# A change to a kernel

A Trainium2 kernel in raw Bass. Each change is traced through the code before it is run; then its result is given, and at the end why.

## The inputs

The reference program's inputs, by name, type and shape:

~~~text
x: float32 [16, 96, 128, 128]
L0_conv_conv0_w: float32 [32, 32, 3, 3]
L0_conv_conv0_b: float32 [32]
L0_conv_conv05_w: float32 [64, 64, 1, 1]
L0_conv_conv05_b: float32 [64]
L0_conv_conv1_w: float32 [64, 64, 1, 1]
L0_conv_conv1_b: float32 [64]
L0_conv_conv2_w: float32 [96, 96, 3, 3]
L0_conv_conv2_b: float32 [96]
L0_conv_alpha_w1: float32 [8, 32]
L0_conv_alpha_b1: float32 [8]
L0_conv_alpha_w2: float32 [1, 8]
L0_conv_alpha_b2: float32 [1]
L0_conv_gfreq_w1: float32 [8, 32]
L0_conv_gfreq_b1: float32 [8]
L0_conv_gfreq_w2: float32 [128, 8]
L0_conv_gfreq_b2: float32 [128]
L0_conv_gsp_w1: float32 [8, 32]
L0_conv_gsp_b1: float32 [8]
L0_conv_gsp_w2: float32 [64, 8]
L0_conv_gsp_b2: float32 [64]
L0_conv_gfft_w1: float32 [8, 32]
L0_conv_gfft_b1: float32 [8]
L0_conv_gfft_w2: float32 [128, 8]
L0_conv_gfft_b2: float32 [128]
~~~

## The kernel

This version passes the check below. Parts that the changes do not touch are left out, as marked.

~~~python
from contextlib import ExitStack
import numpy as np
import concourse.bass as bass
from concourse import mybir
F32 = mybir.dt.float32
F32R = mybir.dt.float32r
ALU = mybir.AluOpType
ACT = mybir.ActivationFunctionType
N = 128
C = 96
G = C // 3
ROWS = 4
S = N // ROWS
PX = ROWS * N
HW = N * N
NP = 5
EPS = 1e-5
TWO_PI = 6.283185
ROUND = 12582912.0
CHUNK = 4096
PIECE = 512
LAG = 2
GROUP = 4
RING = GROUP * ROWS + 2
SHIFTS = ((0, 0), (0, 1), (0, 2), (1, 0))
CORNERS = (((0, 0), (0, 1, 2, 3)), ((2, 0), (0, 1, 2)), ((1, 1), (0, 1)))
assert S == G and S % GROUP == 0
def eigenvectors():
# ... lines 29 to 36 left out
    P = np.zeros((N, N))
# ... lines 38 to 46 left out
    CS = P @ shifted @ P.T
# ... lines 48 to 54 left out
    E = np.zeros((N, N + 1))
# ... lines 56 to 59 left out
def constants():
    f32 = np.float32
    E = eigenvectors().astype(np.float64)
    n = np.arange(N)
    odd = n % 2 == 1
    hil = np.where(odd, 2 / N / np.tan(np.pi * np.where(odd, n, 1) / N), 0.0)
    HT = hil[(n[None, :] - n[:, None]) % N]
# ... lines 67 to 70 left out
    ones = E.sum(1)
# ... lines 72 to 79 left out
    for k, src in enumerate((0, G, 2 * G)):
# ... lines 81 to 89 left out
def build(nc, x, out, cs):
    NS = x.shape[0]
    x_rows = x.rearrange("n c h w -> n c (h w)")
    x_img = x[:, G:C].rearrange("n (t c) h w -> n c h t w", t=2)
    x_mix = x_rows[:, G:C].rearrange("n (t c) f -> n c t f", t=2)
    out_rows = out.rearrange("n c h w -> n c (h w)")
    scr = nc.dram_tensor("planes", (2, 2, C, HW), F32, kind="Internal").ap()
    scr_y = scr[:, 0, 0:2 * G].rearrange("b (t c) (h w) -> b c h t w", t=2, w=N)
    scr_h = scr[:, 1, 0:3 * G].rearrange("b (t c) (h w) -> b c h t w", t=3, w=N)
    scr_k = scr[:, 0, 2 * G:2 * G + NP].rearrange("b k (h w) -> b h k w", w=N)
    with ExitStack() as ctx:
        def sb(name, shape, dt=F32):
            return ctx.enter_context(nc.sbuf_tensor(name, shape, dt))
        def sem(name):
            return ctx.enter_context(nc.semaphore(name))
        mats = sb("mats", [N, 5, N])
        ET, EYE, HT, FLIP = (mats[:, k, :] for k in range(4))
# ... lines 107 to 112 left out
        b2c = sb("b2c", [C, 1])
# ... lines 114 to 126 left out
        cur_freq = sb("cur_freq", [N, 2 * G])
        cur_fft = sb("cur_fft", [N, G])
# ... lines 129 to 132 left out
        xhi, xlo = sb("xhi", [N, N], F32R), sb("xlo", [N, N], F32R)
        thi, tlo = sb("thi", [N, 2, N], F32R), sb("tlo", [N, 2, N], F32R)
        prow = sb("prow", [2, 2, 3, N])
        pimg = sb("pimg", [N, 4, N])
        arena = sb("arena", [N, 10400])
        at = [0]
        def carve(*dims):
            size = int(np.prod(dims))
            a = arena[:, at[0]:at[0] + size]
            at[0] += size
            assert at[0] <= 10400
            names = " ".join("abc"[:len(dims)])
            if len(dims) == 1:
                return a
            sizes = {k: d for k, d in zip("abc", dims)}
            return a.rearrange(f"p ({names}) -> p {names}", **sizes)
        chunk = [carve(CHUNK) for _ in range(2)]
        at[0] = 0
# ... lines 151 to 155 left out
        ones = carve(N)
# ... lines 157 to 167 left out
        brow = carve(2 * G)
        setup_end = at[0]
        at[0] = 0
        raw = [carve(2, N) for _ in range(2)]
        mixin = [carve(2, PX) for _ in range(2)]
        x0raw = [carve(2, N) for _ in range(2)]
        xres = [carve(PX) for _ in range(2)]
        x0 = carve(2, N + 2)
        htsb = carve(2, N)
        ysb, hsb = carve(2, N), carve(3, N)
        sq = carve(2, PX)
        mixed = carve(PX)
        ost = carve(PX)
        at[0] = 0
        stats = sb("stats", [C, HW // PIECE, 6])
        mv = sb("mv", [C, NS, 2])
        mv1 = sb("mv1", [C, 2])
        banks = [ctx.enter_context(nc.psum_tensor(f"bank{i}", [N, 512], F32)) for i in range(8)]
        ps_c2 = banks[0:2]
        ps_mix, ps_c0, ps_t, ps_y, ps_ht, ps_h = banks[2:8]
# ... lines 188 to 202 left out
        ones_out = sem("ones_out")
        border = sem("border")
        raw_in = [sem(f"raw_in{i}") for i in range(2)]
        mix_in = [sem(f"mix_in{i}") for i in range(2)]
        x0_in = [sem(f"x0_in{i}") for i in range(2)]
        res_in = [sem(f"res_in{i}") for i in range(2)]
        y_out, h_out, px_out, pl_out = sem("y_out"), sem("h_out"), sem("px_out"), sem("pl_out")
        xs_sb, t_ps, th_sb, tl_sb = sem("xs_sb"), sem("t_ps"), sem("th_sb"), sem("tl_sb")
        xh_sb = sem("xh_sb")
        ht_ps, ht_sb = sem("ht_ps"), sem("ht_sb")
        y_ps, y_sb = sem("y_ps"), sem("y_sb")
        h_ps, h_sb = sem("h_ps"), sem("h_sb")
        x0_sb, c0_ps, c0_sb = sem("x0_sb"), sem("c0_ps"), sem("c0_sb")
        mix_ps, sq_sb, sum_sb = sem("mix_ps"), sem("sq_sb"), sem("sum_sb")
# ... lines 217 to 220 left out
        c2_ps, px_sb = sem("c2_ps"), sem("px_sb")
        tab_sb, el_sb, g_ps = sem("tab_sb"), sem("el_sb"), sem("g_ps")
        gh_sb, gl_sb = sem("gh_sb"), sem("gl_sb")
        row_ps, row_sb, pl_ps, pl_sb = sem("row_ps"), sem("row_sb"), sem("pl_ps"), sem("pl_sb")
        back_sb = sem("back_sb")
        credited = sem("credited")
        turns = sem("turns")
        credits = [(s, 1) for s in (t_ps, th_sb, tl_sb, xs_sb, xh_sb, ht_ps, ht_sb, y_ps, y_sb, h_ps, h_sb, x0_sb, c0_ps,
                                    c0_sb, mix_ps, sq_sb, sum_sb, abs_sb, fft_sb, hi_sb, lo_sb,
                                    shift_sb, twin_sb, border_sb, lo2_sb,
                                    c2_ps, px_sb, tab_sb, el_sb, g_ps, gh_sb, gl_sb, row_ps, row_sb,
                                    pl_ps, pl_sb, back_sb)]
        credits += [(s, 16) for s in (y_out, h_out, px_out, pl_out)]
        def done(item, per=1):
            return (item + 1) * per + per
        def before(item, per=1):
            return item * per + per
        def strips(eng, step):
            for k in range(GROUP):
                step(k, 0, k)
            with eng.Fori(1, S // GROUP - 1) as g:
                for k in range(GROUP):
                    step(g * GROUP + k, g, k)
            for k in range(GROUP):
                step(S - GROUP + k, S // GROUP - 1, k)
        def is_strip(s, which):
            return isinstance(s, int) and s == which
        def uses(image, g, k):
            return image * (S // 2) + (g * 2 + (k // 2 + 1))
        loads = [(mats[:, :, :], cs["c_mats"]), (cols[:, :], cs["c_cols"]),
                 (w0l[:, :, :, :], cs["w0l"]), (b0c[:, :], cs["b0c"]), (b2c[:, :], cs["b2c"]),
                 (b1rows[:, :], cs["b1rows"]), (row0[:, :], cs["c_row0"])]
# ... lines 253 to 257 left out
        NCH = HW // CHUNK
        PER = CHUNK // PIECE
        FC = min(NS, 512 // (2 * G))
        NFC = NS // FC
        WIDTH = (2 * G, 2 * G, G)
        GOBANK = (0, 2, 5)
# ... lines 264 to 269 left out
        def _(sp):
# ... lines 271 to 278 left out
            for dst, src in set_loads:
                sp.dma_start(dst, src).then_inc(setup_in, 16)
            sp.wait_ge(ones_sb, 1)
            for par in range(2):
                sp.dma_start(scr_k[par, :, NP - 1, :], ones).then_inc(ones_out, 16)
            sp.wait_ge(credited, 1)
            def load_raw(m, f, c, slot, first):
                if not first:
                    sp.wait_ge(t_ps, f)
                    sp.wait_ge(ht_ps, f)
                sp.dma_start(raw[slot], x_img[m, c]).then_inc(raw_in[slot], 16)
            def load_planes(par, b, s, slot, first):
                if not first:
                    sp.wait_ge(mix_ps, b)
                sp.dma_start(mixin[slot][G:3 * G],
                             scr[par, :, 0:2 * G, bass.ds(s * PX, PX)].rearrange("t q f -> q t f"))\
                  .then_inc(mix_in[slot], 16)
                sp.dma_start(mixin[slot][3 * G:3 * G + NP, 0, :],
                             scr[par, 0, 2 * G:2 * G + NP, bass.ds(s * PX, PX)])\
                  .then_inc(mix_in[slot], 16)
                sp.dma_start(mixin[slot][3 * G:4 * G, 1, :],
                             scr[par, 1, 2 * G:3 * G, bass.ds(s * PX, PX)])\
                  .then_inc(mix_in[slot], 16)
            def load_strip(n, b, s, slot, first, last):
                if not first:
                    sp.wait_ge(mix_ps, b)
                    sp.wait_ge(x0_sb, b)
                sp.dma_start(mixin[slot][0:G], x_mix[n, :, :, bass.ds(s * PX, PX)])\
                  .then_inc(mix_in[slot], 16)
                for r in range(4):
                    p0 = 1 if first and r == 0 else 0
                    p1 = 1 if last and r == 3 else 2
                    if p1 - p0 == 2:
                        odd = r // 2
                        rows = x[n, 0:G, bass.ds(s * ROWS + (r - 1 - odd), 4), :]\
                            .rearrange("c (p t) w -> c p t w", t=2)[:, :, odd, :]
                    else:
                        rows = x[n, 0:G, bass.ds(s * ROWS + (2 * p0 + r - 1), 1), :]
                    sp.dma_start(x0raw[slot][r * G:(r + 1) * G, p0:p1, :], rows)\
                      .then_inc(x0_in[slot], 16)
            def load_residual(n, b, s, slot, first):
                if not first:
                    sp.wait_ge(px_sb, b)
                sp.dma_start(xres[slot][0:C], x_rows[n, :, bass.ds(s * PX, PX)])\
                  .then_inc(res_in[slot], 16)
            def store_channel(par, f, c):
                sp.wait_ge(y_sb, done(f))
                sp.wait_ge(h_sb, done(f))
                sp.sem_inc(turns, 1)
                sp.dma_start(scr_y[par, c], ysb).then_inc(y_out, 16)
                sp.dma_start(scr_h[par, c], hsb).then_inc(h_out, 16)
            def store_planes(m):
                sp.wait_ge(pl_sb, done(m))
                sp.dma_start(scr_k[m % 2, :, 0:4, :], pimg[:, :, :]).then_inc(pl_out, 16)
            def store_strip(n, b, s):
                sp.wait_ge(px_sb, done(b))
                sp.dma_start(out_rows[n, :, bass.ds(s * PX, PX)], ost[0:C]).then_inc(px_out, 16)
            def sample(n, front, back):
                if back:
                    sp.wait_ge(y_out, done(n * S + (S - 1), 16))
                    sp.wait_ge(h_out, done(n * S + (S - 1), 16))
                    sp.wait_ge(pl_out, done(n, 16))
                    load_planes(n % 2, n * S, 0, 0, True)
                    load_strip(n, n * S, 0, 0, True, False)
                m = n + 1 if back else n
                if front:
                    load_raw(m, m * S, 0, 0, True)
                def step(s, g, k):
                    slot, b = k % 2, n * S + s
                    if not is_strip(s, S - 1):
                        if back:
                            load_planes(n % 2, b + 1, s + 1, 1 - slot, False)
                            load_strip(n, b + 1, s + 1, 1 - slot, False, is_strip(s, S - 2))
                        if front:
                            load_raw(m, m * S + s + 1, s + 1, 1 - slot, False)
                    if back and not is_strip(s, 0):
                        load_residual(n, b - 1, s - 1, 1 - slot, is_strip(s, 1))
                    if front:
                        store_channel(m % 2, m * S + s, s)
                    if back and not (is_strip(s, 0) or is_strip(s, 1)):
                        store_strip(n, b - LAG, s - LAG)
                strips(sp, step)
                if back:
                    load_residual(n, n * S + (S - 1), S - 1, 1, False)
                    for s in range(S - LAG, S):
                        store_strip(n, n * S + s, s)
            store_planes(0)
            sample(0, True, False)
            store_planes(1)
            with sp.Fori(0, NS - 1) as n:
                sample(n, True, True)
                store_planes(n + 2)
            sample(NS - 1, False, True)
            sp.wait_ge(y_out, done(NS * S - 1, 16))
            sp.wait_ge(h_out, done(NS * S - 1, 16))
            sp.wait_ge(pl_out, done(NS, 16))
            sp.wait_ge(px_out, done(NS * S - 1, 16))
        @block.tensor
        def _(pe):
            mm = pe.matmul
# ... lines 379 to 407 left out
            for n in range(NS):
                last = mm(banks[7][2 * G:3 * G, n:n + 1], w_fft[0:C, n, :], bmir[0:C, n:n + 1],
                          start=True, stop=True)
            last.then_inc(sums_ps, 1)
            pe.wait_ge(credited, 1)
            def transforms_in(f, slot, filled):
                pe.wait_ge(xs_sb, done(f))
                pe.wait_ge(tl_sb, before(f))
                mm(ps_t[:, 0:2 * N], xhi[:, :], ghi[:, 1:3, :], start=True, stop=False)
                mm(ps_t[:, 0:2 * N], xhi[:, :], glo[:, 1:3, :], start=False, stop=False)
                mm(ps_t[:, 0:2 * N], xlo[:, :], ghi[:, 1:3, :], start=False, stop=True)\
                    .then_inc(t_ps, 1)
                pe.wait_ge(raw_in[slot], filled * 16)
                pe.wait_ge(ht_sb, before(f))
                pe.transpose(ps_ht[:, 0:N], raw[slot][:, 1, :], EYE)
                pe.transpose(ps_ht[:, N:2 * N], raw[slot][:, 1, :], FLIP).then_inc(ht_ps, 1)
            def transforms_out(f):
                pe.wait_ge(tl_sb, done(f))
                pe.wait_ge(y_sb, before(f))
                for part in range(2):
                    cut = slice(1 - part, 3 - part)
# ... lines 429 to 434 left out
                pe.wait_ge(ht_sb, done(f))
                pe.wait_ge(h_sb, before(f))
                mm(ps_h[:, 0:N], htsb[:, 0, :], HT, start=True, stop=True)
                mm(ps_h[:, 2 * N:3 * N], htsb[:, 1, :], mats[:, 4, :], start=True, stop=True)
                pe.transpose(ps_h[:, N:2 * N], htsb[:, 1, :], FLIP).then_inc(h_ps, 1)
            def mixes(b, slot, filled, first):
                pe.wait_ge(x0_sb, done(b))
                pe.wait_ge(c0_sb, before(b))
                for dw in range(3):
                    for p in range(2):
                        last = mm(ps_c0[p * 2 * G:(p + 1) * 2 * G, 0:N],
                                  cur_w0[:, dw].rearrange("p a b -> p (a b)"),
                                  x0[:, p, dw:dw + N], start=(dw == 0), stop=(dw == 2))
                last.then_inc(c0_ps, 1)
                pe.wait_ge(mix_in[slot], filled * 64)
                pe.wait_ge(sq_sb, before(b))
                pe.wait_ge(fft_sb, before(b))
                mm(ps_mix[2 * G:3 * G, :], cur_fft[:, :], mixin[slot][:, 1, :],
                   start=True, stop=not first)
                last = mm(ps_mix[0:2 * G, :], cur_freq[0:C + NP, :], mixin[slot][0:C + NP, 0, :],
                          start=True, stop=True)
                if first:
                    last = mm(ps_mix[2 * G:3 * G, 0:N], b1rows[:, :], row0[:, :],
                              start=False, stop=True)
                last.then_inc(mix_ps, 1)
# ... lines 460 to 483 left out
            def last_conv(n, s, g, k):
                last_conv_begin(n, s, g, k, tail=True)
                last_conv_end(k)
            def make_g(m):
                pe.wait_ge(el_sb, done(m))
                mm(ps_t[:, 0:2 * N], ET, el[:, :, :], start=True, stop=True).then_inc(g_ps, 1)
                for k, bank in enumerate((ps_y, ps_h)):
                    for j, a in enumerate((0, 2, 1)):
                        last = mm(bank[0:2, j * N:(j + 1) * N], cur_tab[:, 4 * k + a:4 * k + a + 2],
                                  ET, start=True, stop=True)
                last.then_inc(row_ps, 1)
            def make_planes(m):
                pe.wait_ge(row_sb, done(m))
                for k in range(2):
                    last = mm(ps_ht[:, k * 2 * N:(k + 1) * 2 * N], prow[:, k, 0, :],
                              prow[:, k, 1:3, :], start=True, stop=True)
                last.then_inc(pl_ps, 1)
            def sample(n, front, back):
                m = n + 1 if back else n
                if front:
                    pe.wait_ge(gl_sb, done(m))
                if back:
                    pe.wait_ge(back_sb, done(n))
                def step(s, g, k):
                    slot = k % 2
                    conv = back and not (is_strip(s, 0) or is_strip(s, 1))
                    j = (k - LAG) % GROUP
                    if back:
                        mixes(n * S + s, slot, uses(n, g, k), is_strip(s, 0))
                    if front:
                        transforms_in(m * S + s, slot, uses(m, g, k))
                    if conv:
                        last_conv_begin(n, s - LAG, g if k >= LAG else g - 1, j)
                    if front:
                        transforms_out(m * S + s)
                    if conv:
                        last_conv_end(j)
                strips(pe, step)
            make_g(0)
            make_planes(0)
            pe.wait_ge(pl_sb, done(0))
            sample(0, True, False)
            pe.wait_ge(y_sb, done(S - 1))
            pe.wait_ge(h_sb, done(S - 1))
            make_g(1)
            make_planes(1)
            with pe.Fori(0, NS - 1) as n:
                pe.wait_ge(pl_sb, done(n + 1))
                sample(n, True, True)
                last_conv(n, S - 2, S // GROUP - 1, GROUP - 2)
                pe.wait_ge(y_sb, done(n * S + (2 * S - 1)))
                pe.wait_ge(h_sb, done(n * S + (2 * S - 1)))
                make_g(n + 2)
                last_conv(n, S - 1, S // GROUP - 1, GROUP - 1)
# ... lines 538 to 542 left out
        def _(act):
# ... lines 544 to 570 left out
            def sample(n, front, back):
                m = n + 1 if back else n
                if back:
                    act.wait_ge(back_sb, done(n))
                def normalise(s, g, k):
                    b, slot = n * S + s, k % 2
                    first, last = is_strip(s, 0), is_strip(s, S - 1)
                    act.wait_ge(x0_in[slot], uses(n, g, k) * 64)
                    act.wait_ge(c0_ps, before(b))
                    if first or last:
                        for p in range(2):
                            v = 1 if first and p == 0 else 2 if last and p == 1 else 0
                            op = act.activation(x0[:, p, 1:N + 1], x0raw[slot][:, p, :],
                                                ACT.Identity, bias=cur_rb[:, v, 1:2],
                                                scale=cur_rb[:, v, 0:1])
                    else:
                        op = act.activation(x0[:, :, 1:N + 1], x0raw[slot], ACT.Identity,
                                            bias=cur_rb[:, 0, 1:2], scale=cur_rb[:, 0, 0:1])
                    op.then_inc(x0_sb, 1)
                def step(s, g, k):
                    b, f = n * S + s, m * S + s
                    if back:
                        act.wait_ge(mix_ps, done(b))
                        act.wait_ge(sum_sb, before(b))
                        act.activation(sq[G:2 * G, 0, :], ps_mix[0:G, :], ACT.Square)
                        act.activation(sq[G:2 * G, 1, :], ps_mix[G:2 * G, :], ACT.Square)\
                           .then_inc(sq_sb, 1)
                    if front:
                        act.wait_ge(t_ps, done(f))
                        act.wait_ge(y_ps, before(f))
                        act.activation(thi[:, :, :], ps_t[:, 0:2 * N], ACT.Copy).then_inc(th_sb, 1)
                    if back:
                        act.wait_ge(sum_sb, done(b))
                        act.wait_ge(lo_sb, before(b))
                        act.activation(mixed[G:2 * G], sq[G:2 * G, 0, :], ACT.Sqrt)\
                           .then_inc(abs_sb, 1)
                        act.wait_ge(c0_sb, done(b))
                        act.wait_ge(fft_sb, done(b))
                        act.wait_ge(abs_sb, done(b))
                        for v in range(2):
                            op = act.activation(rows(0, C, v, k), strip(mixed[0:C]), ACT.Copy)
                        op.then_inc(hi_sb, 1)
                    if front:
                        act.wait_ge(y_ps, done(f))
                        act.wait_ge(y_out, before(f, 16))
                        act.activation(ysb, ps_y[:, 0:2 * N], ACT.Copy).then_inc(y_sb, 1)
                    if back:
                        if not is_strip(s, S - 1):
                            normalise(s + 1, g if k < GROUP - 1 else g + 1, (k + 1) % GROUP)
                        act.wait_ge(lo2_sb, done(b))
                        src = ring32[0:G, 2, k * ROWS + 1:k * ROWS + 1 + ROWS, :]
                        act.activation(ring[2 * G:3 * G, 2, k * ROWS + 1:k * ROWS + 1 + ROWS, 0:N - 1],
                                       src[:, :, 2:N + 1], ACT.Copy)
                        act.activation(ring[3 * G:4 * G, 2, k * ROWS:k * ROWS + ROWS, 1:N + 1],
                                       src[:, :, 1:N + 1], ACT.Copy).then_inc(shift_sb, 1)
                if back:
                    normalise(0, 0, 0)
                strips(act, step)
# ... lines 629 to 636 left out
        def _(pool):
            pool.memset(ring32, 0.0).then_inc(border, 1)
            pool.wait_ge(credited, 1)
            def sample(n, front, back):
                m = n + 1 if back else n
                def step(s, g, k):
                    slot = k % 2
                    if front:
                        f = m * S + s
                        pool.wait_ge(raw_in[slot], uses(m, g, k) * 16)
                        pool.wait_ge(t_ps, before(f))
                        pool.wait_ge(xs_sb, before(f))
                        if back:
                            pool.wait_ge(sum_sb, before(n * S + s))
                        pool.sem_inc(turns, 1)
                        pool.tensor_copy(xhi[:, :], raw[slot][:, 0, :]).then_inc(xh_sb, 1)
                        pool.wait_ge(xh_sb, done(f))
                        pool.tensor_tensor(xlo[:, :], raw[slot][:, 0, :], xhi[:, :].bitcast(F32),
                                           ALU.subtract).then_inc(xs_sb, 1)
                    if back:
                        b = n * S + s
                        pool.wait_ge(sq_sb, done(b))
                        pool.wait_ge(abs_sb, before(b))
                        if front:
                            pool.wait_ge(xs_sb, done(m * S + s))
                        pool.wait_ge(sum_sb, before(b))
                        pool.tensor_tensor(sq[G:2 * G, 0, :], sq[G:2 * G, 0, :], sq[G:2 * G, 1, :],
                                           ALU.add).then_inc(sum_sb, 1)
                strips(pool, step)
            sample(0, True, False)
            with pool.Fori(0, NS - 1) as n:
                sample(n, True, True)
            sample(NS - 1, False, True)
        @block.vector
        def _(dve):
# ... lines 672 to 796 left out
            def table(m):
                dve.wait_ge(row_ps, before(m))
                cp(cur_tab[:, :], tab[:, m, :]).then_inc(tab_sb, 1)
                dve.wait_ge(tab_sb, done(m))
                dve.wait_ge(g_ps, before(m))
                for j in range(2):
                    op = ts(el[:, j, :], ET, cur_tab[:, 8 + j:9 + j], None, ALU.mult)
                op.then_inc(el_sb, 1)
            def plane_rows(m):
                dve.wait_ge(row_ps, done(m))
                dve.wait_ge(pl_ps, before(m))
                for k, bank in enumerate((ps_y, ps_h)):
                    op = cp(prow[:, k].rearrange("p a b -> p (a b)"), bank[0:2, 0:3 * N])
                op.then_inc(row_sb, 1)
            def planes(m):
                dve.wait_ge(pl_ps, done(m))
                dve.wait_ge(pl_out, before(m, 16))
                cp(pimg[:, :, :].rearrange("p a b -> p (a b)"), ps_ht[:, :]).then_inc(pl_sb, 1)
# ... lines 815 to 829 left out
            def low_g(m):
                dve.wait_ge(gh_sb, done(m))
                tt(glo[:, 1:3, :], ps_t[:, 0:2 * N].rearrange("p (a b) -> p a b", a=2),
                   ghi[:, 1:3, :].bitcast(F32), ALU.subtract)
                stt(glo[:, 0, :], ps_t[:, N:2 * N], -1.0, ghi[:, 0, :].bitcast(F32),
                    ALU.mult, ALU.subtract).then_inc(gl_sb, 1)
            def last_conv(b, slot, filled):
                dve.wait_ge(c2_ps, done(b))
                dve.wait_ge(res_in[slot], filled * 16)
                dve.wait_ge(px_out, before(b, 16))
                stt(ost[0:C], ps_c2[slot][0:C, :], b2c[:, 0:1], xres[slot][0:C],
                    ALU.add, ALU.add).then_inc(px_sb, 1)
            def sample(n, front, back, prepare):
                m = n + 1 if back else n
                def step(s, g, k):
                    b, f, slot = n * S + s, m * S + s, k % 2
                    if back:
                        dve.wait_ge(c0_ps, done(b))
                        dve.wait_ge(hi_sb, before(b))
# ... lines 849 to 874 left out
                        op.then_inc(lo_sb, 1)
                    if front:
                        dve.wait_ge(h_ps, done(f))
                        dve.wait_ge(h_out, before(f, 16))
                        cp(hsb.rearrange("p a b -> p (a b)"), ps_h[:, 0:3 * N]).then_inc(h_sb, 1)
                    if is_strip(s, S - 1) and prepare:
                        table(m + 1)
                    if back and not (is_strip(s, 0) or is_strip(s, 1)):
                        last_conv(b - LAG, slot, uses(n, g, k) - 1)
                    if back:
                        if is_strip(s, 0):
                            dve.sem_inc(twin_sb, 1)
# ... lines 887 to 898 left out
                strips(dve, step)
                if back and prepare:
                    weights(n + 1)
                for s in range(S - LAG, S):
                    if back:
                        last_conv(n * S + s, s % 2, (n + 1) * (S // 2))
                    if s == S - LAG and prepare and back:
                        plane_rows(m + 1)
                if back and prepare:
                    low_g(m + 1)
                    planes(m + 1)
            table(0)
            plane_rows(0)
            low_g(0)
# ... lines 913 to 935 left out
    for k, (name, at) in enumerate((("alpha", G), ("gfreq", G), ("gfft", 2 * G), ("gsp", 0))):
# ... lines 937 to 962 left out
def kernel(**inputs):
# ... lines 964 to 970 left out
    aps = {k: nc.dram_tensor("in_" + k, a.shape, mybir.dt.from_np(a.dtype), kind="ExternalInput").ap()
           for k, a in arrays.items()}
    out = nc.dram_tensor("out", x.shape, mybir.dt.from_np(x.dtype), kind="ExternalOutput").ap()
# ... lines 974 to 978 left out
~~~

## The check

Each version is built for the chip and then run in the instruction-level simulator with its race detector on. The run must end, and the outputs must be finite and agree with the reference within bounds. A version can fail by a data race, a semaphore race, a deadlock, NaN or inf, wrong values, a read of memory that it has not written, or a refusal by the build. The simulator fills memory that was never written with NaN and refuses most reads of bytes that still belong to an earlier tile. The race detector takes semaphore waits and drains, with what follows from them, as order. Queue order serves between TensorE's matmuls and transposes, except in the row-tile case below; on another engine it does not order a compute instruction's write after an earlier compute instruction's read, whatever the distance. It also counts as data races, when nothing orders them, two engines on one PSUM bank and 32-partition quadrant, reads included; two matmuls from different row tiles of one tiling mode into one bank and quadrant; and two Pool instructions in which different Q7 cores both read or both write the same 16 partitions, the cores being counted from each operand's start partition. A wait on an engine's compute instruction covers its earlier compute instructions. Most reads of SBUF or PSUM bytes last written under another tensor's name are refused, padding included.

## Change 1, to the kernel above

~~~diff
--- before.py
+++ after.py
@@ -90,13 +90,13 @@
 def build(nc, x, out, cs):
     NS = x.shape[0]
     x_rows = x.rearrange("n c h w -> n c (h w)")
-    x_img = x[:, G:C].rearrange("n (t c) h w -> n c h t w", t=2)
+    x_img = x[:, G:C].rearrange("n (t c) h w -> n t h c w", t=2)
     x_mix = x_rows[:, G:C].rearrange("n (t c) f -> n c t f", t=2)
     out_rows = out.rearrange("n c h w -> n c (h w)")
-    scr = nc.dram_tensor("planes", (2, 2, C, HW), F32, kind="Internal").ap()
-    scr_y = scr[:, 0, 0:2 * G].rearrange("b (t c) (h w) -> b c h t w", t=2, w=N)
-    scr_h = scr[:, 1, 0:3 * G].rearrange("b (t c) (h w) -> b c h t w", t=3, w=N)
-    scr_k = scr[:, 0, 2 * G:2 * G + NP].rearrange("b k (h w) -> b h k w", w=N)
+    scr = nc.dram_tensor("planes", (2, 5 * G, HW), F32, kind="Internal").ap()
+    scr_img = scr.rearrange("b (t c) (h w) -> b c h t w", t=5, w=N)
+    scr_k = nc.dram_tensor("constant_planes", (2, NP, HW), F32, kind="Internal").ap()
+    scr_k_img = scr_k.rearrange("b k (h w) -> b h k w", w=N)
     with ExitStack() as ctx:
         def sb(name, shape, dt=F32):
             return ctx.enter_context(nc.sbuf_tensor(name, shape, dt))
@@ -134,13 +134,13 @@
         thi, tlo = sb("thi", [N, 2, N], F32R), sb("tlo", [N, 2, N], F32R)
         prow = sb("prow", [2, 2, 3, N])
         pimg = sb("pimg", [N, 4, N])
-        arena = sb("arena", [N, 10400])
+        arena = sb("arena", [N, 16000])
         at = [0]
         def carve(*dims):
             size = int(np.prod(dims))
             a = arena[:, at[0]:at[0] + size]
             at[0] += size
-            assert at[0] <= 10400
+            assert at[0] <= 16000
             names = " ".join("abc"[:len(dims)])
             if len(dims) == 1:
                 return a
@@ -168,16 +168,16 @@
         brow = carve(2 * G)
         setup_end = at[0]
         at[0] = 0
-        raw = [carve(2, N) for _ in range(2)]
-        mixin = [carve(2, PX) for _ in range(2)]
-        x0raw = [carve(2, N) for _ in range(2)]
-        xres = [carve(PX) for _ in range(2)]
+        raw = [carve(2, 2, N) for _ in range(2)]
+        mixin = [carve(2, 2 * PX) for _ in range(2)]
+        x0raw = [carve(4, N) for _ in range(2)]
+        xres = [carve(2 * PX) for _ in range(2)]
+        ost = [carve(2 * PX) for _ in range(2)]
         x0 = carve(2, N + 2)
         htsb = carve(2, N)
-        ysb, hsb = carve(2, N), carve(3, N)
+        planes_sb = [carve(5, N) for _ in range(2)]
         sq = carve(2, PX)
         mixed = carve(PX)
-        ost = carve(PX)
         at[0] = 0
         stats = sb("stats", [C, HW // PIECE, 6])
         mv = sb("mv", [C, NS, 2])
@@ -204,9 +204,10 @@
         border = sem("border")
         raw_in = [sem(f"raw_in{i}") for i in range(2)]
         mix_in = [sem(f"mix_in{i}") for i in range(2)]
+        planes_in = [sem(f"planes_in{i}") for i in range(2)]
         x0_in = [sem(f"x0_in{i}") for i in range(2)]
         res_in = [sem(f"res_in{i}") for i in range(2)]
-        y_out, h_out, px_out, pl_out = sem("y_out"), sem("h_out"), sem("px_out"), sem("pl_out")
+        ch_out, px_out, pl_out = sem("ch_out"), sem("px_out"), sem("pl_out")
         xs_sb, t_ps, th_sb, tl_sb = sem("xs_sb"), sem("t_ps"), sem("th_sb"), sem("tl_sb")
         xh_sb = sem("xh_sb")
         ht_ps, ht_sb = sem("ht_ps"), sem("ht_sb")
@@ -230,11 +231,15 @@
                                     shift_sb, twin_sb, border_sb, lo2_sb,
                                     c2_ps, px_sb, tab_sb, el_sb, g_ps, gh_sb, gl_sb, row_ps, row_sb,
                                     pl_ps, pl_sb, back_sb)]
-        credits += [(s, 16) for s in (y_out, h_out, px_out, pl_out)]
+        credits += [(pl_out, 16)] + [(s, 32) for s in (ch_out, px_out)]
         def done(item, per=1):
             return (item + 1) * per + per
         def before(item, per=1):
             return item * per + per
+        def stored(item):
+            return item * 16 + 48
+        def stored_two_before(item):
+            return item * 16 + 16
         def strips(eng, step):
             for k in range(GROUP):
                 step(k, 0, k)
@@ -245,8 +250,10 @@
                 step(S - GROUP + k, S // GROUP - 1, k)
         def is_strip(s, which):
             return isinstance(s, int) and s == which
-        def uses(image, g, k):
-            return image * (S // 2) + (g * 2 + (k // 2 + 1))
+        def slot_of(k):
+            return k // 2
+        def uses(image, g):
+            return image * (S // GROUP) + (g + 1)
         loads = [(mats[:, :, :], cs["c_mats"]), (cols[:, :], cs["c_cols"]),
                  (w0l[:, :, :, :], cs["w0l"]), (b0c[:, :], cs["b0c"]), (b2c[:, :], cs["b2c"]),
                  (b1rows[:, :], cs["b1rows"]), (row0[:, :], cs["c_row0"])]
@@ -280,99 +287,98 @@
                 sp.dma_start(dst, src).then_inc(setup_in, 16)
             sp.wait_ge(ones_sb, 1)
             for par in range(2):
-                sp.dma_start(scr_k[par, :, NP - 1, :], ones).then_inc(ones_out, 16)
+                sp.dma_start(scr_k_img[par, :, NP - 1, :], ones).then_inc(ones_out, 16)
             sp.wait_ge(credited, 1)
-            def load_raw(m, f, c, slot, first):
+            def load_raw(m, s, slot, first=False):
                 if not first:
-                    sp.wait_ge(t_ps, f)
-                    sp.wait_ge(ht_ps, f)
-                sp.dma_start(raw[slot], x_img[m, c]).then_inc(raw_in[slot], 16)
-            def load_planes(par, b, s, slot, first):
-                if not first:
-                    sp.wait_ge(mix_ps, b)
-                sp.dma_start(mixin[slot][G:3 * G],
-                             scr[par, :, 0:2 * G, bass.ds(s * PX, PX)].rearrange("t q f -> q t f"))\
-                  .then_inc(mix_in[slot], 16)
-                sp.dma_start(mixin[slot][3 * G:3 * G + NP, 0, :],
-                             scr[par, 0, 2 * G:2 * G + NP, bass.ds(s * PX, PX)])\
-                  .then_inc(mix_in[slot], 16)
-                sp.dma_start(mixin[slot][3 * G:4 * G, 1, :],
-                             scr[par, 1, 2 * G:3 * G, bass.ds(s * PX, PX)])\
-                  .then_inc(mix_in[slot], 16)
-            def load_strip(n, b, s, slot, first, last):
-                if not first:
-                    sp.wait_ge(mix_ps, b)
-                    sp.wait_ge(x0_sb, b)
-                sp.dma_start(mixin[slot][0:G], x_mix[n, :, :, bass.ds(s * PX, PX)])\
-                  .then_inc(mix_in[slot], 16)
+                    sp.wait_ge(t_ps, done(m * S + s - 3))
+                    sp.wait_ge(ht_ps, done(m * S + s - 3))
+                for t in range(2):
+                    sp.dma_start(raw[slot][:, t], x_img[m, t, :, bass.ds(s, 2)])\
+                      .then_inc(raw_in[slot], 16)
+            def load_pixels(n, s, slot, first=False, last=False, now=None):
+                if now is not None:
+                    sp.wait_ge(x0_sb, done(now - 1))
+                r0 = s * ROWS
                 for r in range(4):
                     p0 = 1 if first and r == 0 else 0
-                    p1 = 1 if last and r == 3 else 2
-                    if p1 - p0 == 2:
+                    p1 = 3 if last and r == 3 else 4
+                    if p1 - p0 == 4:
                         odd = r // 2
-                        rows = x[n, 0:G, bass.ds(s * ROWS + (r - 1 - odd), 4), :]\
+                        src = x[n, 0:G, bass.ds(r0 + (r - 1 - odd), 8), :]\
                             .rearrange("c (p t) w -> c p t w", t=2)[:, :, odd, :]
                     else:
-                        rows = x[n, 0:G, bass.ds(s * ROWS + (2 * p0 + r - 1), 1), :]
-                    sp.dma_start(x0raw[slot][r * G:(r + 1) * G, p0:p1, :], rows)\
+                        src = x[n, 0:G, bass.ds(r0 + (2 * p0 + r - 2), 6), :]\
+                            .rearrange("c (p t) w -> c p t w", t=2)[:, :, 1, :]
+                    sp.dma_start(x0raw[slot][r * G:(r + 1) * G, p0:p1, :], src)\
                       .then_inc(x0_in[slot], 16)
-            def load_residual(n, b, s, slot, first):
-                if not first:
-                    sp.wait_ge(px_sb, b)
-                sp.dma_start(xres[slot][0:C], x_rows[n, :, bass.ds(s * PX, PX)])\
+                if now is not None:
+                    sp.wait_ge(mix_ps, done(now - 1))
+                sp.dma_start(mixin[slot][0:G], x_mix[n, :, :, bass.ds(s * PX, 2 * PX)])\
+                  .then_inc(mix_in[slot], 16)
+            def load_planes(par, s, slot):
+                px = bass.ds(s * PX, 2 * PX)
+                sp.dma_start(mixin[slot][G:3 * G, 0], scr[par, 0:2 * G, px])\
+                  .then_inc(planes_in[slot], 16)
+                sp.dma_start(mixin[slot][G:4 * G, 1], scr[par, 2 * G:5 * G, px])\
+                  .then_inc(planes_in[slot], 16)
+                sp.dma_start(mixin[slot][3 * G:3 * G + NP, 0, :], scr_k[par, :, px])\
+                  .then_inc(planes_in[slot], 16)
+            def load_residual(n, s, slot):
+                sp.dma_start(xres[slot][0:C], x_rows[n, :, bass.ds(s * PX, 2 * PX)])\
                   .then_inc(res_in[slot], 16)
-            def store_channel(par, f, c):
+            def store_channel(par, f, c, slot):
                 sp.wait_ge(y_sb, done(f))
                 sp.wait_ge(h_sb, done(f))
                 sp.sem_inc(turns, 1)
-                sp.dma_start(scr_y[par, c], ysb).then_inc(y_out, 16)
-                sp.dma_start(scr_h[par, c], hsb).then_inc(h_out, 16)
-            def store_planes(m):
+                sp.dma_start(scr_img[par, c], planes_sb[slot]).then_inc(ch_out, 16)
+            def store_constants(m):
                 sp.wait_ge(pl_sb, done(m))
-                sp.dma_start(scr_k[m % 2, :, 0:4, :], pimg[:, :, :]).then_inc(pl_out, 16)
-            def store_strip(n, b, s):
-                sp.wait_ge(px_sb, done(b))
-                sp.dma_start(out_rows[n, :, bass.ds(s * PX, PX)], ost[0:C]).then_inc(px_out, 16)
+                sp.dma_start(scr_k_img[m % 2, :, 0:4, :], pimg[:, :, :]).then_inc(pl_out, 16)
+            def store_pixels(n, s, slot):
+                sp.wait_ge(px_sb, done(n * S + s + 1))
+                sp.dma_start(out_rows[n, :, bass.ds(s * PX, 2 * PX)], ost[slot][0:C])\
+                  .then_inc(px_out, 16)
             def sample(n, front, back):
-                if back:
-                    sp.wait_ge(y_out, done(n * S + (S - 1), 16))
-                    sp.wait_ge(h_out, done(n * S + (S - 1), 16))
-                    sp.wait_ge(pl_out, done(n, 16))
-                    load_planes(n % 2, n * S, 0, 0, True)
-                    load_strip(n, n * S, 0, 0, True, False)
                 m = n + 1 if back else n
                 if front:
-                    load_raw(m, m * S, 0, 0, True)
+                    load_raw(m, 0, 0, first=True)
+                if back:
+                    sp.wait_ge(ch_out, stored(n * S + (S - 1)))
+                    sp.wait_ge(pl_out, done(n, 16))
+                    load_planes(n % 2, 0, 0)
+                if front:
+                    store_constants(m)
                 def step(s, g, k):
-                    slot, b = k % 2, n * S + s
-                    if not is_strip(s, S - 1):
+                    slot = k // 2
+                    b = n * S + s
+                    if k % 2 == 0:
+                        if not is_strip(s, S - 2):
+                            if back:
+                                load_pixels(n, s + 2, 1 - slot, last=is_strip(s, S - 4), now=b)
+                                load_planes(n % 2, s + 2, 1 - slot)
+                            if front:
+                                load_raw(m, s + 2, 1 - slot)
+                        elif front:
+                            load_pixels(m, 0, 0, first=True, now=b if back else None)
                         if back:
-                            load_planes(n % 2, b + 1, s + 1, 1 - slot, False)
-                            load_strip(n, b + 1, s + 1, 1 - slot, False, is_strip(s, S - 2))
-                        if front:
-                            load_raw(m, m * S + s + 1, s + 1, 1 - slot, False)
-                    if back and not is_strip(s, 0):
-                        load_residual(n, b - 1, s - 1, 1 - slot, is_strip(s, 1))
+                            if not is_strip(s, 0) and not is_strip(s, 2):
+                                sp.wait_ge(px_sb, done(b - 3))
+                            load_residual(n, s, slot)
                     if front:
-                        store_channel(m % 2, m * S + s, s)
-                    if back and not (is_strip(s, 0) or is_strip(s, 1)):
-                        store_strip(n, b - LAG, s - LAG)
+                        store_channel(m % 2, m * S + s, s, k % 2)
+                    if back and k % 2 == 1 and not is_strip(s, 1):
+                        store_pixels(n, s - 3, 1 - slot)
                 strips(sp, step)
                 if back:
-                    load_residual(n, n * S + (S - 1), S - 1, 1, False)
-                    for s in range(S - LAG, S):
-                        store_strip(n, n * S + s, s)
-            store_planes(0)
+                    store_pixels(n, S - 2, 1)
             sample(0, True, False)
-            store_planes(1)
             with sp.Fori(0, NS - 1) as n:
                 sample(n, True, True)
-                store_planes(n + 2)
             sample(NS - 1, False, True)
-            sp.wait_ge(y_out, done(NS * S - 1, 16))
-            sp.wait_ge(h_out, done(NS * S - 1, 16))
-            sp.wait_ge(pl_out, done(NS, 16))
-            sp.wait_ge(px_out, done(NS * S - 1, 16))
+            sp.wait_ge(ch_out, stored(NS * S - 1))
+            sp.wait_ge(pl_out, done(NS - 1, 16))
+            sp.wait_ge(px_out, stored(NS * (S // 2) - 1))
         @block.tensor
         def _(pe):
             mm = pe.matmul
@@ -410,17 +416,22 @@
                           start=True, stop=True)
             last.then_inc(sums_ps, 1)
             pe.wait_ge(credited, 1)
-            def transforms_in(f, slot, filled):
+            def transforms_in(m, s, g, k):
+                f, first, image = m * S + s, is_strip(s, 0), raw[slot_of(k)][:, 1, k % 2, :]
+                if first:
+                    pe.wait_ge(gl_sb, done(m))
                 pe.wait_ge(xs_sb, done(f))
                 pe.wait_ge(tl_sb, before(f))
                 mm(ps_t[:, 0:2 * N], xhi[:, :], ghi[:, 1:3, :], start=True, stop=False)
                 mm(ps_t[:, 0:2 * N], xhi[:, :], glo[:, 1:3, :], start=False, stop=False)
                 mm(ps_t[:, 0:2 * N], xlo[:, :], ghi[:, 1:3, :], start=False, stop=True)\
                     .then_inc(t_ps, 1)
-                pe.wait_ge(raw_in[slot], filled * 16)
+                pe.wait_ge(raw_in[slot_of(k)], uses(m, g) * 32)
                 pe.wait_ge(ht_sb, before(f))
-                pe.transpose(ps_ht[:, 0:N], raw[slot][:, 1, :], EYE)
-                pe.transpose(ps_ht[:, N:2 * N], raw[slot][:, 1, :], FLIP).then_inc(ht_ps, 1)
+                if first:
+                    pe.wait_ge(pl_sb, done(m))
+                pe.transpose(ps_ht[:, 0:N], image, EYE)
+                pe.transpose(ps_ht[:, N:2 * N], image, FLIP).then_inc(ht_ps, 1)
             def transforms_out(f):
                 pe.wait_ge(tl_sb, done(f))
                 pe.wait_ge(y_sb, before(f))
@@ -437,7 +448,11 @@
                 mm(ps_h[:, 0:N], htsb[:, 0, :], HT, start=True, stop=True)
                 mm(ps_h[:, 2 * N:3 * N], htsb[:, 1, :], mats[:, 4, :], start=True, stop=True)
                 pe.transpose(ps_h[:, N:2 * N], htsb[:, 1, :], FLIP).then_inc(h_ps, 1)
-            def mixes(b, slot, filled, first):
+            def mixes(n, s, g, k):
+                b, first, slot = n * S + s, is_strip(s, 0), slot_of(k)
+                px = slice(k % 2 * PX, (k % 2 + 1) * PX)
+                if first:
+                    pe.wait_ge(back_sb, done(n))
                 pe.wait_ge(x0_sb, done(b))
                 pe.wait_ge(c0_sb, before(b))
                 for dw in range(3):
@@ -446,12 +461,13 @@
                                   cur_w0[:, dw].rearrange("p a b -> p (a b)"),
                                   x0[:, p, dw:dw + N], start=(dw == 0), stop=(dw == 2))
                 last.then_inc(c0_ps, 1)
-                pe.wait_ge(mix_in[slot], filled * 64)
+                pe.wait_ge(mix_in[slot], uses(n, g) * 16)
+                pe.wait_ge(planes_in[slot], uses(n, g) * 48)
                 pe.wait_ge(sq_sb, before(b))
                 pe.wait_ge(fft_sb, before(b))
-                mm(ps_mix[2 * G:3 * G, :], cur_fft[:, :], mixin[slot][:, 1, :],
+                mm(ps_mix[2 * G:3 * G, :], cur_fft[:, :], mixin[slot][:, 1, px],
                    start=True, stop=not first)
-                last = mm(ps_mix[0:2 * G, :], cur_freq[0:C + NP, :], mixin[slot][0:C + NP, 0, :],
+                last = mm(ps_mix[0:2 * G, :], cur_freq[0:C + NP, :], mixin[slot][0:C + NP, 0, px],
                           start=True, stop=True)
                 if first:
                     last = mm(ps_mix[2 * G:3 * G, 0:N], b1rows[:, :], row0[:, :],
@@ -500,18 +516,13 @@
                 last.then_inc(pl_ps, 1)
             def sample(n, front, back):
                 m = n + 1 if back else n
-                if front:
-                    pe.wait_ge(gl_sb, done(m))
-                if back:
-                    pe.wait_ge(back_sb, done(n))
                 def step(s, g, k):
-                    slot = k % 2
                     conv = back and not (is_strip(s, 0) or is_strip(s, 1))
                     j = (k - LAG) % GROUP
                     if back:
-                        mixes(n * S + s, slot, uses(n, g, k), is_strip(s, 0))
+                        mixes(n, s, g, k)
                     if front:
-                        transforms_in(m * S + s, slot, uses(m, g, k))
+                        transforms_in(m, s, g, k)
                     if conv:
                         last_conv_begin(n, s - LAG, g if k >= LAG else g - 1, j)
                     if front:
@@ -521,14 +532,12 @@
                 strips(pe, step)
             make_g(0)
             make_planes(0)
-            pe.wait_ge(pl_sb, done(0))
             sample(0, True, False)
             pe.wait_ge(y_sb, done(S - 1))
             pe.wait_ge(h_sb, done(S - 1))
             make_g(1)
             make_planes(1)
             with pe.Fori(0, NS - 1) as n:
-                pe.wait_ge(pl_sb, done(n + 1))
                 sample(n, True, True)
                 last_conv(n, S - 2, S // GROUP - 1, GROUP - 2)
                 pe.wait_ge(y_sb, done(n * S + (2 * S - 1)))
@@ -573,18 +582,18 @@
                 if back:
                     act.wait_ge(back_sb, done(n))
                 def normalise(s, g, k):
-                    b, slot = n * S + s, k % 2
+                    b, src = n * S + s, x0raw[slot_of(k)][:, k % 2 * 2:k % 2 * 2 + 2, :]
                     first, last = is_strip(s, 0), is_strip(s, S - 1)
-                    act.wait_ge(x0_in[slot], uses(n, g, k) * 64)
+                    act.wait_ge(x0_in[slot_of(k)], uses(n, g) * 64)
                     act.wait_ge(c0_ps, before(b))
                     if first or last:
                         for p in range(2):
                             v = 1 if first and p == 0 else 2 if last and p == 1 else 0
-                            op = act.activation(x0[:, p, 1:N + 1], x0raw[slot][:, p, :],
+                            op = act.activation(x0[:, p, 1:N + 1], src[:, p, :],
                                                 ACT.Identity, bias=cur_rb[:, v, 1:2],
                                                 scale=cur_rb[:, v, 0:1])
                     else:
-                        op = act.activation(x0[:, :, 1:N + 1], x0raw[slot], ACT.Identity,
+                        op = act.activation(x0[:, :, 1:N + 1], src, ACT.Identity,
                                             bias=cur_rb[:, 0, 1:2], scale=cur_rb[:, 0, 0:1])
                     op.then_inc(x0_sb, 1)
                 def step(s, g, k):
@@ -612,8 +621,8 @@
                         op.then_inc(hi_sb, 1)
                     if front:
                         act.wait_ge(y_ps, done(f))
-                        act.wait_ge(y_out, before(f, 16))
-                        act.activation(ysb, ps_y[:, 0:2 * N], ACT.Copy).then_inc(y_sb, 1)
+                        act.wait_ge(ch_out, stored_two_before(f))
+                        act.activation(planes_sb[k % 2][:, 0:2, :], ps_y[:, 0:2 * N], ACT.Copy).then_inc(y_sb, 1)
                     if back:
                         if not is_strip(s, S - 1):
                             normalise(s + 1, g if k < GROUP - 1 else g + 1, (k + 1) % GROUP)
@@ -640,18 +649,18 @@
             def sample(n, front, back):
                 m = n + 1 if back else n
                 def step(s, g, k):
-                    slot = k % 2
+                    image = raw[slot_of(k)][:, 0, k % 2, :]
                     if front:
                         f = m * S + s
-                        pool.wait_ge(raw_in[slot], uses(m, g, k) * 16)
+                        pool.wait_ge(raw_in[slot_of(k)], uses(m, g) * 32)
                         pool.wait_ge(t_ps, before(f))
                         pool.wait_ge(xs_sb, before(f))
                         if back:
                             pool.wait_ge(sum_sb, before(n * S + s))
                         pool.sem_inc(turns, 1)
-                        pool.tensor_copy(xhi[:, :], raw[slot][:, 0, :]).then_inc(xh_sb, 1)
+                        pool.tensor_copy(xhi[:, :], image).then_inc(xh_sb, 1)
                         pool.wait_ge(xh_sb, done(f))
-                        pool.tensor_tensor(xlo[:, :], raw[slot][:, 0, :], xhi[:, :].bitcast(F32),
+                        pool.tensor_tensor(xlo[:, :], image, xhi[:, :].bitcast(F32),
                                            ALU.subtract).then_inc(xs_sb, 1)
                     if back:
                         b = n * S + s
@@ -833,16 +842,18 @@
                    ghi[:, 1:3, :].bitcast(F32), ALU.subtract)
                 stt(glo[:, 0, :], ps_t[:, N:2 * N], -1.0, ghi[:, 0, :].bitcast(F32),
                     ALU.mult, ALU.subtract).then_inc(gl_sb, 1)
-            def last_conv(b, slot, filled):
+            def last_conv(n, s, g, k):
+                b, slot, half = n * S + s, slot_of(k), slice(k % 2 * PX, (k % 2 + 1) * PX)
                 dve.wait_ge(c2_ps, done(b))
-                dve.wait_ge(res_in[slot], filled * 16)
-                dve.wait_ge(px_out, before(b, 16))
-                stt(ost[0:C], ps_c2[slot][0:C, :], b2c[:, 0:1], xres[slot][0:C],
+                dve.wait_ge(res_in[slot], uses(n, g) * 16)
+                if k % 2 == 0:
+                    dve.wait_ge(px_out, stored_two_before(n * (S // 2) + (g * 2 + slot)))
+                stt(ost[slot][0:C, half], ps_c2[k % 2][0:C, :], b2c[:, 0:1], xres[slot][0:C, half],
                     ALU.add, ALU.add).then_inc(px_sb, 1)
             def sample(n, front, back, prepare):
                 m = n + 1 if back else n
                 def step(s, g, k):
-                    b, f, slot = n * S + s, m * S + s, k % 2
+                    b, f = n * S + s, m * S + s
                     if back:
                         dve.wait_ge(c0_ps, done(b))
                         dve.wait_ge(hi_sb, before(b))
@@ -875,12 +886,13 @@
                         op.then_inc(lo_sb, 1)
                     if front:
                         dve.wait_ge(h_ps, done(f))
-                        dve.wait_ge(h_out, before(f, 16))
-                        cp(hsb.rearrange("p a b -> p (a b)"), ps_h[:, 0:3 * N]).then_inc(h_sb, 1)
+                        dve.wait_ge(ch_out, stored_two_before(f))
+                        cp(planes_sb[k % 2][:, 2:5, :].rearrange("p a b -> p (a b)"),
+                           ps_h[:, 0:3 * N]).then_inc(h_sb, 1)
                     if is_strip(s, S - 1) and prepare:
                         table(m + 1)
                     if back and not (is_strip(s, 0) or is_strip(s, 1)):
-                        last_conv(b - LAG, slot, uses(n, g, k) - 1)
+                        last_conv(n, s - LAG, g if k >= LAG else g - 1, (k - LAG) % GROUP)
                     if back:
                         if is_strip(s, 0):
                             dve.sem_inc(twin_sb, 1)
@@ -899,13 +911,14 @@
                 strips(dve, step)
                 if back and prepare:
                     weights(n + 1)
-                for s in range(S - LAG, S):
-                    if back:
-                        last_conv(n * S + s, s % 2, (n + 1) * (S // 2))
-                    if s == S - LAG and prepare and back:
-                        plane_rows(m + 1)
+                if back:
+                    last_conv(n, S - 2, S // GROUP - 1, GROUP - 2)
                 if back and prepare:
+                    plane_rows(m + 1)
                     low_g(m + 1)
+                if back:
+                    last_conv(n, S - 1, S // GROUP - 1, GROUP - 1)
+                if back and prepare:
                     planes(m + 1)
             table(0)
             plane_rows(0)
~~~

### Trace

**1. Hunks in order.**
- DRAM: `x_img` becomes `n t h c w`. `scr` becomes `(2, 5*G, HW)`, and `scr_k` becomes a tensor of its own.
- Arena grows to 16000. `raw`, `mixin`, `x0raw` and `xres` hold strip pairs. `ost` has two slots, and `planes_sb` (two slots) replaces `ysb` and `hsb`.
- Semaphores: `planes_in` is added. `ch_out` replaces `y_out` and `h_out`. `ch_out` and `px_out` get 32 credits. `stored`, `stored_two_before` and `slot_of` are new, and `uses` counts pairs.
- SP: loads run per pair, one store per channel, output stores per pair, and `store_constants` moves to the sample start.
- PE: the `gl_sb`, `pl_sb` and `back_sb` waits move into `transforms_in` and `mixes`, and pixel halves are sliced.
- ACT, Pool: half-slot operands, and `ch_out` waits on ACT.
- DVE: `last_conv` per half, `hsb` becomes `planes_sb[k % 2][:, 2:5, :]`, and the sample end is reordered.

**2. Arena space.** In floats: `raw` 1024, `mixin` 4096, `x0raw` 1024, `xres` 2048, `ost` 2048, `x0` 260, `htsb` 256, `planes_sb` 1280, `sq` 1024, `mixed` 512. The sum is 13572, below 16000. Growth is 22400 bytes per partition; the total over all tensors cannot be formed from the printed lines.

**3. Do the new DRAM planes map as before?** `scr_img[par, c]` is [h, 5, w] and takes `planes_sb[slot]`, [128, 5, 128]. Plane t of channel c lands at row t*32+c. `mixin[slot][G:3 * G, 0]` takes rows 0 to 63 (the y planes), and `mixin[slot][G:4 * G, 1]` takes rows 64 to 159 (the h planes). `scr_k[par, :, px]` fills partitions 96 to 100. `x_mix` fills partitions 0 to 31 of both halves. Every partition read by `mixes` has a writer.

**4. Are the x0 rows right and inside the image?** Position p, group r needs row r0+2p+r-1.
- General branch, r=2: start r0, odd member, so r0+1+2p. Correct.
- First pair, r=0, p0=1: six rows from 0, odd members 1, 3, 5. Correct.
- Last pair, r0=120, r=3: six rows from 121, odd members 122, 124, 126. Correct.

The omitted row 3 on partitions 96 to 127 of slot 1 was filled by earlier pairs. The omitted row 0 on partitions 0 to 31 of slot 0 sits at arena offset 5120, inside `chunk[1]` (4096 to 8191); the line that fills the chunk is left out, as is the masking `cur_rb` line.

**5. Load counts and slot reuse.**
- Slots: strips 0,1 use slot 0 and strips 2,3 use slot 1, with eight fills per slot and image; `uses(n, g)` is n*8+g+1. Multipliers: `raw_in` 32 (two DMAs), `x0_in` 64 (four), `mix_in` 16 (one), `planes_in` 48 (three). All agree.
- Trip s=2: `load_pixels` fills slot 0 with strips 4,5 after `x0_sb` and `mix_ps` reach `done(b - 1)`, strip 1, the last reader.
- Trip s=26 loads strips 28,29 after strip 25.
- Trip s=30 loads the next image into slot 0 after strip 29.
- `load_raw(m, s + 2, ...)` waits for `done(m * S + s - 1)` on `t_ps` and `ht_ps`. `t_ps` follows `xs_sb`, so Pool has finished too.

Each fill is issued only after the earlier fill of its semaphore was waited for and consumed, so these waits have one set of increments.

**6. Residuals.** At s=4, `sp.wait_ge(px_sb, done(b - 3))` covers strip 1, the last reader of slot 0. At s=0 and s=2 the skipped waits are covered by the previous image's `store_pixels` waits at s=31 and after the strips.

**7. Can the moved waits deadlock?**
- SP at s=4 blocks on `px_sb` for strip 1, produced in DVE step 3. That step needs channel stores up to 1 and strips loaded at SP step 2 or earlier, so it advances.
- At a sample end, DVE runs `last_conv(S-2)`, `plane_rows`, `low_g`, `last_conv(S-1)`, `planes`. PE issues `make_g(n + 2)` before its last convolution, and `el_sb` comes from `table` at strip 31.
- The `gh_sb` producer is in `copy_g`, left out; the PE tail after `last_conv(n, S - 1, ...)` is also left out.
- `store_constants(m)` follows `load_planes`, so `mixes` of strip 0 does not depend on it, and `pl_out` at `done(n, 16)` counts exactly n+1 stores issued.

No cycle shows in the printed lines.

**8. Do the moved PE waits leave PSUM uncovered?** `ps_t` is first written in `transforms_in`, after `gl_sb`, and `ps_ht` after `pl_sb`. `mixes` writes `ps_c0` and `ps_mix`, which the generator work does not use.

**9. Channel stores: can `ch_out` tell which store finished?** Credit is 32 and each store adds 16. ACT and DVE wait for `stored_two_before(f)` = 16f+16, meant as "stores 0 to f-2 have landed".
- f=0: 16, and f=1: 32. Credits alone meet both.
- f=2: 48. Store 0 must have landed, since it reads `planes_sb[0]`, about to be overwritten.

Which stores can be in flight then? `store_channel` waits only for `y_sb` and `h_sb` at `done(f)`, then issues. For f=1 these follow ACT and DVE waits at 32, which say nothing about store 0. So SP may issue store 1 while store 0 is unfinished, and both increment `ch_out`. The value 48 can be reached by store 1's increments, or by a mixture of both.

**10. Does the queue close it?** Both stores leave from SP. The Trainium skill's page "DMA: Bandwidth & Descriptors" says completion is not FIFO per issuing engine, and that two in-flight DMAs sharing one semaphore can satisfy a count before the earlier has landed; it calls for one semaphore per in-flight slot. `sp.sem_inc(turns, 1)` waits for nothing. No SP wait on `ch_out` stands between stores within a sample. The middle trip f=10, threshold 176, repeats it with stores 8 and 9. The wait has no unique set of increments.

**11. The thresholds on `px_out`.** DVE waits for `stored_two_before(pair)`. At pair 2 the threshold is 48; `store_pixels` waits only for `px_sb`, and pair 1's DVE wait was met by credit. `ch_out`'s case appears already in the front-only sample.

**12. Whole-count waits.** `stored(n * S + (S - 1))` and the final `stored(NS * (S // 2) - 1)` ask for every increment issued so far, so those are unambiguous.

**13. Weighing.** Mapping, slots, counts and progress close on the printed lines. What remains is the shared `ch_out` semaphore with two stores in flight, met at f=2 of the first sample. A consequent overwrite of `planes_sb` under an unfinished store would be a data race, but it follows from the ambiguous wait, which exists by construction on every run. The forecast is a semaphore race on `ch_out`. The remaining doubt is whether the check treats same-queue DMA completions as ordered.

Verdict before the run: it fails with a semaphore race (chance of passing: 17 in 100).

### Result

The version failed with a semaphore race.

~~~text
SemaphoreRace: Activation (I-2936) waits for semaphore $143 ch_out >= 48, which can be met by SP (I-129) (incremented it to 48) and also by SP (I-133) (incremented it to 64): on hardware the wait may pass after either.
~~~

## Trying a fix

Step 9: I-2936 is ACT's wait at f=2, threshold 48; I-129 is store 0, taking the credit 32 to 48, and I-133 is store 1, taking it to 64. Step 11 looks at the same kind of threshold on `px_out`. Each slot needs its own semaphore.

~~~diff
--- before.py
+++ after.py
@@ -208,5 +208,7 @@
         x0_in = [sem(f"x0_in{i}") for i in range(2)]
         res_in = [sem(f"res_in{i}") for i in range(2)]
-        ch_out, px_out, pl_out = sem("ch_out"), sem("px_out"), sem("pl_out")
+        ch_out = [sem(f"ch_out{i}") for i in range(2)]
+        px_out = [sem(f"px_out{i}") for i in range(2)]
+        pl_out = sem("pl_out")
         xs_sb, t_ps, th_sb, tl_sb = sem("xs_sb"), sem("t_ps"), sem("th_sb"), sem("tl_sb")
         xh_sb = sem("xh_sb")
@@ -232,13 +234,11 @@
                                     c2_ps, px_sb, tab_sb, el_sb, g_ps, gh_sb, gl_sb, row_ps, row_sb,
                                     pl_ps, pl_sb, back_sb)]
-        credits += [(pl_out, 16)] + [(s, 32) for s in (ch_out, px_out)]
+        credits += [(s, 16) for s in (pl_out, *ch_out, *px_out)]
         def done(item, per=1):
             return (item + 1) * per + per
         def before(item, per=1):
             return item * per + per
-        def stored(item):
-            return item * 16 + 48
-        def stored_two_before(item):
-            return item * 16 + 16
+        def channel_uses(image, g, k):
+            return image * (S // 2) + (g * 2 + k // 2)
         def strips(eng, step):
             for k in range(GROUP):
@@ -332,5 +332,5 @@
                 sp.wait_ge(h_sb, done(f))
                 sp.sem_inc(turns, 1)
-                sp.dma_start(scr_img[par, c], planes_sb[slot]).then_inc(ch_out, 16)
+                sp.dma_start(scr_img[par, c], planes_sb[slot]).then_inc(ch_out[slot], 16)
             def store_constants(m):
                 sp.wait_ge(pl_sb, done(m))
@@ -339,5 +339,5 @@
                 sp.wait_ge(px_sb, done(n * S + s + 1))
                 sp.dma_start(out_rows[n, :, bass.ds(s * PX, 2 * PX)], ost[slot][0:C])\
-                  .then_inc(px_out, 16)
+                  .then_inc(px_out[slot], 16)
             def sample(n, front, back):
                 m = n + 1 if back else n
@@ -345,5 +345,6 @@
                     load_raw(m, 0, 0, first=True)
                 if back:
-                    sp.wait_ge(ch_out, stored(n * S + (S - 1)))
+                    for i in range(2):
+                        sp.wait_ge(ch_out[i], before((n + 1) * (S // 2), 16))
                     sp.wait_ge(pl_out, done(n, 16))
                     load_planes(n % 2, 0, 0)
@@ -377,7 +378,9 @@
                 sample(n, True, True)
             sample(NS - 1, False, True)
-            sp.wait_ge(ch_out, stored(NS * S - 1))
+            for i in range(2):
+                sp.wait_ge(ch_out[i], before(NS * (S // 2), 16))
             sp.wait_ge(pl_out, done(NS - 1, 16))
-            sp.wait_ge(px_out, stored(NS * (S // 2) - 1))
+            for i in range(2):
+                sp.wait_ge(px_out[i], before(NS * (S // GROUP), 16))
         @block.tensor
         def _(pe):
@@ -622,5 +625,5 @@
                     if front:
                         act.wait_ge(y_ps, done(f))
-                        act.wait_ge(ch_out, stored_two_before(f))
+                        act.wait_ge(ch_out[k % 2], before(channel_uses(m, g, k), 16))
                         act.activation(planes_sb[k % 2][:, 0:2, :], ps_y[:, 0:2 * N], ACT.Copy).then_inc(y_sb, 1)
                     if back:
@@ -848,5 +851,5 @@
                 dve.wait_ge(res_in[slot], uses(n, g) * 16)
                 if k % 2 == 0:
-                    dve.wait_ge(px_out, stored_two_before(n * (S // 2) + (g * 2 + slot)))
+                    dve.wait_ge(px_out[slot], uses(n, g) * 16)
                 stt(ost[slot][0:C, half], ps_c2[k % 2][0:C, :], b2c[:, 0:1], xres[slot][0:C, half],
                     ALU.add, ALU.add).then_inc(px_sb, 1)
@@ -887,5 +890,5 @@
                     if front:
                         dve.wait_ge(h_ps, done(f))
-                        dve.wait_ge(ch_out, stored_two_before(f))
+                        dve.wait_ge(ch_out[k % 2], before(channel_uses(m, g, k), 16))
                         cp(planes_sb[k % 2][:, 2:5, :].rearrange("p a b -> p (a b)"),
                            ps_h[:, 0:3 * N]).then_inc(h_sb, 1)
~~~

Each slot's semaphore starts at 16, and its next store is issued only after ACT and DVE, or DVE alone for `px_out`, have passed the wait for the previous one. Per image a slot gets 16 channel stores or 8 pixel stores, which the new thresholds count. Two semaphores are added and no SBUF. The remaining risk is a second fault hidden by the first, such as a race or wrong value resting on left-out setup lines. Chance of passing: 80 in 100.

The patched version passed the check.

The pass confirms that the patched version as a whole meets the check; it was not run on a chip. The patch cures the fault: each wait now counts the stores of its own slot. Two stores can still be in flight, so the change keeps its overlap; the cost is two more semaphores. No run tested the `px_out` hunks alone. `pl_out` needs no mending, because `planes` waits for all earlier stores of `pimg`.

## Why change 1 failed

The deciding rule is on the Trainium skill's DMA page: completion is not FIFO per issuing engine, and two DMAs in flight on one semaphore can meet a count before the earlier one has landed.

Before the change, `ysb` and `hsb` had one copy each, and `before(f, 16)` on `y_out` and `h_out` required all earlier stores before a refill, so each semaphore had one store in flight.

A chip could be harmed: ACT or DVE could overwrite `planes_sb[0]` while store 0 still reads it (not run).

The trace in hindsight. The forecast was right, and by the real cause. Steps 9 and 10 decided it, and both hold: the credits alone meet the first two waits, no SP wait on `ch_out` stands between the two stores, and the shared queue does not order the two stores' increments on `ch_out`.

The recount agrees on 13572 floats in step 2, on 176 at f=10, and on 48 for pixel pair 2.

Step 7 places SP's stop for strip 1 one trip late: `store_pixels` at s=3 already waits for `px_sb` of that strip, so the wait at s=4 is met when SP reaches it. SP issues channel store 3 before that stop, and DVE step 3 needs only stores up to 1, so its finding of progress stands.

The result settles the doubt in step 13: the checker does not take the increments of these two stores on `ch_out` as ordered by their queue. Nothing on `px_out` (step 11) was reported by the run; the patched version changes its waits too, with `px_out[slot]` and `uses(n, g) * 16`. Step 4 (chunk fill, `cur_rb`) and step 7 (`copy_g`, the PE tail) left points open on left-out lines; the patched version, which keeps those lines, passed.

To carry over. When a single store buffer becomes two and the refill wait is relaxed to "the store two before", check whether two stores can be in flight on one semaphore. If they can, an intermediate count does not say which one landed. Give each slot its own semaphore, or issue the later store only after a wait that shows the earlier one has landed; the second way gives up the overlap of the two stores.
